# A change to a kernel

A Trainium2 kernel in Tile. Each change is traced through the code before it is run; then its result is given, and at the end why.

## The inputs

From the reference program:

~~~python
kernel_name = 'mk_xattn_ffn_d1_seqx_r2_5da952'
~~~

The reference program's inputs, by name, type and shape:

~~~text
x: float32 [16, 512, 512]
ctx_2048: float32 [16, 512, 1024]
mask_BxS2_if0: int32 [16, 512]
L0_xattn_W_in: float32 [512, 512]
L0_xattn_b_in: float32 [512]
L0_xattn_g_res: float32 [512]
L0_xattn_g_init: float32 [1024]
L0_ffn_W_r: float32 [512, 512]
L0_ffn_W_k: float32 [512, 512]
L0_ffn_W_v: float32 [512, 512]
L0_ffn_mu_r: float32 [512]
L0_ffn_mu_k: float32 [512]
~~~

## The kernel

This version passes the check below.

~~~python
import math
from contextlib import ExitStack
import numpy as np
import concourse.bass as bass
import concourse.tile as tile
from concourse import mybir
from concourse._compat import with_exitstack
F32 = mybir.dt.float32
F32R = mybir.dt.float32r
F16 = mybir.dt.float16
BF16 = mybir.dt.bfloat16
I32 = mybir.dt.int32
AF = mybir.ActivationFunctionType
ALU = mybir.AluOpType
AX = mybir.AxisListType
PSUM = bass.MemoryType.PSUM
DRAM = bass.MemoryType.DRAM
P = 128
ENGINES = ("tensor", "vector", "scalar", "gpsimd", "sync")
T = 512
D = 512
DG = 1024
NJ = 4
NC = 4
EPSILON = 0.001
BCOEF = float(np.exp(np.float32(-EPSILON)))
ADEC = -math.expm1(-EPSILON)
class InOrder:
    def __init__(self, tc):
        for name in ENGINES:
            setattr(self, name, InOrderEngine(tc, getattr(tc.nc, name)))
class InOrderEngine:
    def __init__(self, tc, engine):
        self._tc, self._engine = tc, engine
    def __getattr__(self, name):
        op = getattr(self._engine, name)
        def issue(*args, **kwargs):
            return self._tc.keep_in_program_order(op(*args, **kwargs))
        return issue
@with_exitstack
def block_kernel(
    ctx: ExitStack,
    tc: tile.TileContext,
    x: bass.AP,
    xT: bass.AP,
    cx: bass.AP,
    mask: bass.AP,
    winT: bass.AP,
    brow: bass.AP,
    ginit: bass.AP,
    wrT: bass.AP,
    wkT: bass.AP,
    wvT: bass.AP,
    cols_d: bass.AP,
    consts_d: bass.AP,
    tri_d: bass.AP,
    out: bass.AP,
):
    nc = InOrder(tc)
    NB = x.shape[0]
    cpool = ctx.enter_context(tc.tile_pool(name="cpool", bufs=1))
    wpool = ctx.enter_context(tc.tile_pool(name="wpool", bufs=1))
    xpool = ctx.enter_context(tc.tile_pool(name="xpool", bufs=3))
    rpool = ctx.enter_context(tc.tile_pool(name="rpool", bufs=2))
    apool = ctx.enter_context(tc.tile_pool(name="apool", bufs=4))
    gpool = ctx.enter_context(tc.tile_pool(name="gpool", bufs=5))
    hpool = ctx.enter_context(tc.tile_pool(name="hpool", bufs=4))
    tpool = ctx.enter_context(tc.tile_pool(name="tpool", bufs=2))
    spool = ctx.enter_context(tc.tile_pool(name="spool", bufs=3))
    dpool = ctx.enter_context(tc.tile_pool(name="dpool", bufs=3, space=DRAM))
    ps_mm = ctx.enter_context(tc.tile_pool(name="ps_mm", bufs=3, space=PSUM))
    ps_tr = ctx.enter_context(tc.tile_pool(name="ps_tr", bufs=4, space=PSUM))
    ps_c = ctx.enter_context(tc.tile_pool(name="ps_c", bufs=1, space=PSUM))
    x_of, raw_of, xh_of, mv_of, rs_of, s_of, cx_of, sq_of = ({} for _ in range(8))
    pc_of, pa_of, pk_of, pr_of, pw_of, tr_of, pm_of = ({} for _ in range(7))
    r2_of, y_of, pv_of, m_of, kr_of, ka_of, sg_of = ({} for _ in range(7))
    def load_raw(b):
        raw_of[b] = []
        for h in range(2):
            t = rpool.tile([P, 2, T], F32, tag="raw", name=f"raw{b}_{h}")
            nc.sync.dma_start(
                t, xT[b].rearrange("(p cc) t -> p cc t", cc=NC)[:, 2 * h : 2 * h + 2]
            )
            raw_of[b].append(t)
    def load_x(b):
        t = xpool.tile([P, NJ, D], F32, tag="x", name=f"x{b}")
        nc.sync.dma_start(t, x[b].rearrange("(p j) d -> p j d", j=NJ))
        x_of[b] = t
    def load_ctx(b, j):
        t = gpool.tile([P, DG], F32, tag="cx", name=f"cx{b}_{j}")
        nc.sync.dma_start(t, cx[b].rearrange("(p j) d -> p j d", j=NJ)[:, j])
        cx_of[(b, j)] = t
    tri = cpool.tile([P, P], F16, name="tri")
    ones = cpool.tile([P, P], F16, name="ones")
    consts = cpool.tile([P, 3, P], F32, name="consts")
    iota, scan_m, ident = consts[:, 0], consts[:, 1], consts[:, 2]
    b_bc = cpool.tile([P, D], F32, name="b_bc")
    g_bc = cpool.tile([P, D], F32, name="g_bc")
    cols = cpool.tile([P, 3, NC], F32, name="cols")
    g_c, mu = cols[:, 0], cols[:, 1:3]
    om = cpool.tile([P, 2, NC], F32, name="om")
    msk = cpool.tile([P, NC, NB], I32, name="msk")
    mhalf = cpool.tile([P, NJ], F32, name="mhalf")
    plug = cpool.tile([P, NB, NJ], I32, name="plug")
    wh, wl, wstage = {}, {}, {}
    def load_w(nm, src, tag):
        wstage[nm] = []
        for h in range(2):
            t = hpool.tile([P, 2, D], F32, tag=tag, name=f"ws{nm}{h}")
            for g in range(2):
                nc.sync.dma_start(t[:, g], src[:, 2 * h + g])
            wstage[nm] += [t[:, 0], t[:, 1]]
        wh[nm] = wpool.tile([P, NC, D], F32R, name=f"wh{nm}")
        wl[nm] = wpool.tile([P, NC, D], F32R, name=f"wl{nm}")
    def hi_w(nm, c):
        nc.scalar.copy(wh[nm][:, c], wstage[nm][c])
    def lo_w(nm, c, eng):
        eng.tensor_tensor(
            wl[nm][:, c], wstage[nm][c], wh[nm][:, c].bitcast(F32), ALU.subtract
        )
    def prep_wa_mean():
        gm = tpool.tile([P, NC, P], F32, tag="pv", name="gm")
        nc.vector.tensor_scalar(
            gm, g_c.unsqueeze(2).broadcast_to([P, NC, P]), 1.0 / D, None, ALU.mult
        )
        pm = ps_mm.tile([P, D], F32, tag="mm", name="pm")
        for c in range(NC):
            nc.tensor.matmul(
                pm, gm[:, c], wstage["a"][c], start=(c == 0), stop=(c == NC - 1)
            )
        pm_of["a"] = pm
    def prep_wa(c):
        w = wstage["a"][c]
        nc.vector.scalar_tensor_tensor(
            w, w, g_c[:, c : c + 1], pm_of["a"], ALU.mult, ALU.subtract
        )
        hi_w("a", c)
    hj = cpool.tile([P, 2, NC, NB], F32, name="hj")
    ohj = cpool.tile([P, NC, NB, NJ], F16, name="ohj")
    lh_of, cp_of = [], {}
    def limbs():
        lm = tpool.tile([P, NC, 3, NB], I32, tag="pv", name="lm")
        nc.vector.tensor_scalar(lm[:, :, 0], msk, 2047, None, ALU.bitwise_and)
        nc.vector.tensor_scalar(
            lm[:, :, 1], msk, 11, 2047, ALU.arith_shift_right, ALU.bitwise_and
        )
        nc.vector.tensor_scalar(lm[:, :, 2], msk, 22, None, ALU.arith_shift_right)
        lh = tpool.tile([P, NC, 3, NB], F16, tag="kr", name="lh")
        nc.vector.tensor_copy(lh, lm)
        pc = ps_c.tile([P, NC, 3, NB], F32, tag="c", name="pcum")
        for c in range(NC):
            for k in range(c + 1):
                nc.tensor.matmul(
                    pc[:, c], tri if k == c else ones, lh[:, k], start=(k == 0), stop=(k == c)
                )
        lh_of.append(pc)
    def boundaries():
        pc = lh_of.pop()
        cum = tpool.tile([P, 3, NC, NB], I32, tag="kr", name="cum")
        for w in range(3):
            nc.vector.tensor_copy(cum[:, w], pc[:, :, w])
        for w, sh in ((1, 11), (2, 22)):
            nc.vector.tensor_scalar(cum[:, w], cum[:, w], sh, None, ALU.logical_shift_left)
        neg = tpool.tile([P, NC, NB], I32, tag="sg", name="neg")
        v = cum[:, 0]
        nc.vector.memset(neg, -1)
        for t in (cum[:, 1], cum[:, 2], msk, neg):
            nc.gpsimd.tensor_tensor(v, v, t, ALU.add)
        nc.vector.tensor_scalar(neg, v, 31, T, ALU.arith_shift_right, ALU.bitwise_and)
        nc.gpsimd.tensor_tensor(v, v, neg, ALU.add)
        nc.vector.tensor_scalar(cum[:, 1], v, 2, None, ALU.arith_shift_right)
        nc.vector.tensor_scalar(cum[:, 2], v, 3, None, ALU.bitwise_and)
        nc.vector.tensor_copy(hj, cum[:, 1:3])
        nc.vector.tensor_tensor(
            ohj,
            hj[:, 1].unsqueeze(3).broadcast_to([P, NC, NB, NJ]),
            iota[:, 0:NJ].unsqueeze(1).unsqueeze(1).broadcast_to([P, NC, NB, NJ]),
            ALU.is_equal,
        )
    def make_plug(b0, n, eng):
        cp = ps_c.tile([P, n * (NJ + 1)], F32, tag="c", name=f"cp{b0}")
        cnt = cp[:, : n * NJ].rearrange("p (b j) -> p b j", j=NJ)
        pb = cp[:, n * NJ :]
        for b in range(b0, b0 + n):
            ohp = tpool.tile([P, NC, P], F16, tag="pv", name=f"ohp{b}")
            eng.tensor_tensor(
                ohp,
                hj[:, 0, :, b].unsqueeze(2).broadcast_to([P, NC, P]),
                iota.unsqueeze(1).broadcast_to([P, NC, P]),
                ALU.is_equal,
            )
            for c in range(NC):
                nc.tensor.matmul(
                    cnt[:, b - b0], ohp[:, c], ohj[:, c, b], start=(c == 0), stop=(c == NC - 1)
                )
        cp_of[b0] = cnt, pb
    def end_plug(b0, n):
        cnt, pb = cp_of.pop(b0)
        bm = spool.tile([P, n, NJ], F16, tag="bm", name=f"bm{b0}", bufs=1)
        nc.vector.tensor_scalar(bm, cnt, 1.0, None, ALU.min)
        for j in range(1, NJ):
            nc.vector.tensor_tensor(bm[:, :, j], bm[:, :, j], bm[:, :, j - 1], ALU.add)
        nc.tensor.matmul(pb, tri, bm[:, :, NJ - 1], start=True, stop=True)
        pf = spool.tile([P, n, NJ], F32, tag="pf", name=f"pf{b0}", bufs=1)
        nc.vector.tensor_tensor(pf, bm, pb.unsqueeze(2).broadcast_to([P, n, NJ]), ALU.add)
        nc.vector.tensor_scalar(pf, pf, -1.0, 0.0, ALU.add, ALU.max)
        nc.vector.tensor_copy(plug[:, b0 : b0 + n], pf)
    def x_hi(b, c, tag="xh"):
        pool = apool if tag == "xh" else hpool
        t = pool.tile([P, 2, T], F32R, tag=tag, name=f"xh{b}_{c}")
        nc.scalar.copy(t[:, 0], raw_of[b][c // 2][:, c % 2])
        xh_of[b, c] = t
    def x_lo(b, c, eng):
        t = xh_of[b, c]
        eng.tensor_tensor(
            t[:, 1], raw_of[b][c // 2][:, c % 2], t[:, 0].bitcast(F32), ALU.subtract
        )
    def stat1(b, j):
        if j == 0:
            mv_of[b] = (
                spool.tile([P, NJ, 6], F32, tag="st", name=f"st{b}"),
                spool.tile([P, NJ, 2], F32, tag="mv", name=f"mv{b}"),
            )
        st, mv = mv_of[b]
        nc.vector.bn_stats(st[:, j], x_of[b][:, j])
        nc.vector.bn_aggr(mv[:, j], st[:, j])
    def stat1_act(b):
        sm = spool.tile([P, NJ, 2], F32, tag="st", name=f"sm{b}")
        mv_of[b] = sm, spool.tile([P, NJ, 2], F32, tag="mv", name=f"mv{b}")
        for j in range(NJ):
            jk = tpool.tile([P, D], BF16, tag="junk", name=f"jm{b}_{j}", bufs=1)
            nc.scalar.activation(jk, x_of[b][:, j], AF.Copy, accum_out=sm[:, j, 0:1])
        nc.vector.tensor_scalar(sm[:, :, 1], sm[:, :, 0], -1.0 / D, None, ALU.mult)
        for j in range(NJ):
            jk = tpool.tile([P, D], BF16, tag="junk", name=f"jv{b}_{j}", bufs=1)
            nc.scalar.activation(
                jk, x_of[b][:, j], AF.Square, bias=sm[:, j, 1:2], accum_out=sm[:, j, 0:1]
            )
        nc.vector.tensor_scalar(mv_of[b][1][:, :, 1], sm[:, :, 0], 1.0 / D, None, ALU.mult)
    def stat1_end(b, dma=True):
        _, mv = mv_of.pop(b)
        rs = spool.tile([P, NJ], F32, tag="rs", name=f"rs{b}")
        nc.vector.tensor_scalar(rs, mv[:, :, 1], 1.0 + 1e-5, 1e-10, ALU.mult, ALU.add)
        nc.gpsimd.tensor_tensor(rs, rs, mhalf, ALU.pow)
        rs_of[b] = rs
        if dma:
            nc.gpsimd.dma_start(
                x_of[b], b_bc.unsqueeze(1).broadcast_to([P, NJ, D]), accum_op=ALU.add
            )
    def add_b(b, j, eng):
        eng.tensor_tensor(x_of[b][:, j], x_of[b][:, j], b_bc, ALU.add)
    def sq(b, j):
        if j == 0:
            sq_of[b] = spool.tile([P, NJ], F32, tag="sq", name=f"sq{b}")
        jk = tpool.tile([P, DG], BF16, tag="junk", name=f"jk{b}_{j}", bufs=1)
        nc.scalar.activation(jk, cx_of[b, j], AF.Square, accum_out=sq_of[b][:, j : j + 1])
    def sq_end(b):
        nc.vector.tensor_scalar(sq_of[b], sq_of[b], 1.0 / DG, 1e-5, ALU.mult, ALU.add)
        nc.gpsimd.tensor_tensor(sq_of[b], sq_of[b], mhalf, ALU.pow)
    def scan_u(b, j):
        u = cx_of[b, j][:, :D]
        nc.vector.scalar_tensor_tensor(
            u, u, sq_of[b][:, j : j + 1], g_bc, ALU.mult, ALU.mult
        )
    def scan_u2(b, j):
        u = cx_of[b, j][:, :D]
        nc.scalar.activation(u, u, AF.Copy, scale=sq_of[b][:, j : j + 1])
        nc.gpsimd.tensor_tensor(u, u, g_bc, ALU.mult)
    def scan_c(b, j):
        u = cx_of[b, j][:, :D]
        nc.vector.scalar_tensor_tensor(
            u, cx_of[b, j - 1][:, :D], ADEC, u, ALU.mult, ALU.add
        )
    def scan_mm(b):
        pc = ps_c.tile([P, D], F32, tag="c", name=f"pc{b}")
        nc.tensor.matmul(pc, scan_m, cx_of[b, NJ - 1][:, :D], start=True, stop=True)
        pc_of[b] = pc
        s_of[b] = dpool.tile([T, D], F32, tag="dr", name=f"dr{b}")
    def scan_s(b, j):
        u = cx_of[b, j][:, :D]
        nc.vector.scalar_tensor_tensor(u, pc_of[b], ADEC ** (j + 1), u, ALU.mult, ALU.add)
        nc.sync.dma_start(s_of[b].rearrange("(p j) d -> p j d", j=NJ)[:, j], u)
    def mm3(ps, lh, rh):
        n = 0
        for q, w in ((0, 0), (0, 1), (1, 0)):
            for c in range(NC):
                nc.tensor.matmul(
                    ps, lh(c, q, w), rh(c, q, w), start=(n == 0), stop=(n == 3 * NC - 1)
                )
                n += 1
    W2 = lambda nm, w: (wh, wl)[w][nm]
    def a_mm(b, j, pool=None):
        pool, tag = pool or (ps_mm, "mm")
        ps = pool.tile([P, D], F32, tag=tag, name=f"pa{b}_{j}")
        sl = slice(j * P, (j + 1) * P)
        mm3(ps, lambda c, q, w: xh_of[b, c][:, q, sl], lambda c, q, w: W2("a", w)[:, c])
        pa_of[b, j] = ps
    def a_mm4(b, banks):
        pss = []
        for j, (pool, tag) in enumerate(banks):
            pa_of[b, j] = pool.tile([P, D], F32, tag=tag, name=f"pa{b}_{j}")
            pss.append(pa_of[b, j])
        for n, (q, w) in enumerate(((0, 0), (0, 1), (1, 0))):
            for j in range(NJ):
                for c in range(NC):
                    nc.tensor.matmul(
                        pss[j],
                        xh_of[b, c][:, q, j * P : (j + 1) * P],
                        W2("a", w)[:, c],
                        start=(n == 0 and c == 0),
                        stop=(n == 2 and c == NC - 1),
                    )
    def a_end(b, j):
        xt = x_of[b][:, j]
        nc.vector.scalar_tensor_tensor(
            xt, pa_of.pop((b, j)), rs_of[b][:, j : j + 1], xt, ALU.mult, ALU.add
        )
    def gather(b, j):
        nc.gpsimd.indirect_dma_start(
            out=x_of[b][:, j],
            out_offset=None,
            in_=s_of[b],
            in_offset=bass.IndirectOffsetOnAxis(ap=plug[:, b, j : j + 1], axis=0),
            compute_op=ALU.add,
        )
    def stat2(b, j):
        st = spool.tile([P, 6], F32, tag="st2", name=f"st2{b}_{j}", bufs=4)
        mv = spool.tile([P, 2], F32, tag="mv2", name=f"mv2{b}_{j}", bufs=4)
        r = spool.tile([P, 2], F32, tag="r2", name=f"r2{b}_{j}", bufs=4)
        nc.vector.bn_stats(st, x_of[b][:, j])
        nc.vector.bn_aggr(mv, st)
        nc.vector.tensor_scalar(r[:, 0:1], mv[:, 1:2], 1e-5, None, ALU.add)
        nc.gpsimd.tensor_tensor(r[:, 0:1], r[:, 0:1], mhalf[:, 0:1], ALU.pow)
        r2_of[b, j] = (mv, r)
    def bias2(b, j):
        mv, r = r2_of[b, j]
        nc.vector.scalar_tensor_tensor(
            r[:, 1:2], mv[:, 0:1], -1.0, r[:, 0:1], ALU.mult, ALU.mult
        )
    def norm2(b, j):
        mv, r = r2_of.pop((b, j))
        y = tpool.tile([P, D], F32, tag="y", name=f"y{b}_{j}")
        nc.scalar.activation(
            y, x_of[b][:, j], AF.Identity, scale=r[:, 0:1], bias=r[:, 1:2]
        )
        y_of[b, j] = y
    def transp(b, j):
        if j == 0:
            tr_of[b] = [
                ps_tr.tile([P, T], F32, tag="tr", name=f"tr{b}_{c}") for c in range(NC)
            ]
        y = y_of.pop((b, j))
        for c in range(NC):
            nc.tensor.transpose(
                tr_of[b][c][:, j * P : (j + 1) * P], y[:, c * P : (c + 1) * P], ident
            )
    def mix_prev(b, w, c):
        pt, o = tr_of[b][c], om[:, w, c : c + 1]
        pv = tpool.tile([P, T], F32, tag="pv", name=f"pv{b}_{w}_{c}")
        nc.vector.memset(pv[:, 0:1], 0.0)
        nc.scalar.activation(pv[:, P:], pt[:, : T - P], AF.Copy, scale=o)
        nc.scalar.activation(pv[:, 1:P], pt[:, T - P : T - 1], AF.Copy, scale=o)
        pv_of[b, w, c] = pv
    def mix(b, w, c):
        pv = pv_of[b, w, c]
        nc.vector.scalar_tensor_tensor(
            pv, tr_of[b][c], mu[:, w, c : c + 1], pv, ALU.mult, ALU.add
        )
    def mix_hi(b, w, c):
        pv = pv_of[b, w, c]
        t = hpool.tile([P, 2, T], F32R, tag=f"m{w}", name=f"m{b}_{w}_{c}")
        nc.scalar.copy(t[:, 0], pv)
        m_of[b, w, c] = t
    def mix_lo(b, w, c):
        t = m_of[b, w, c]
        nc.vector.tensor_tensor(
            t[:, 1], pv_of.pop((b, w, c)), t[:, 0].bitcast(F32), ALU.subtract
        )
    def k_mm(b, d):
        ps = ps_mm.tile([P, T], F32, tag="mm", name=f"pk{b}_{d}")
        sl = slice(d * P, (d + 1) * P)
        mm3(ps, lambda c, q, w: W2("k", w)[:, c, sl], lambda c, q, w: m_of[b, 1, c][:, q])
        pk_of[b, d] = ps
    def k_relu(b, d):
        kr = tpool.tile([P, T], F32, tag="kr", name=f"kr{b}_{d}")
        nc.scalar.activation(kr, pk_of[b, d], AF.Relu)
        kr_of[b, d] = kr
    def k_sq(b, d):
        kr = kr_of[b, d]
        nc.vector.scalar_tensor_tensor(kr, pk_of.pop((b, d)), 0.0, kr, ALU.max, ALU.mult)
    def k_hi(b, d):
        kr = kr_of[b, d]
        t = hpool.tile([P, 2, T], F32R, tag="ka", name=f"ka{b}_{d}")
        nc.scalar.copy(t[:, 0], kr)
        ka_of[b, d] = t
    def k_lo(b, d, eng):
        t = ka_of[b, d]
        eng.tensor_tensor(t[:, 1], kr_of.pop((b, d)), t[:, 0].bitcast(F32), ALU.subtract)
    def r_mm(b, j):
        ps = ps_mm.tile([P, D], F32, tag="mm", name=f"pr{b}_{j}")
        sl = slice(j * P, (j + 1) * P)
        mm3(ps, lambda c, q, w: m_of[b, 0, c][:, q, sl], lambda c, q, w: W2("r", w)[:, c])
        pr_of[b, j] = ps
    def r_sig(b, j):
        sg = tpool.tile([P, D], F32, tag="sg", name=f"sg{b}_{j}")
        nc.scalar.activation(sg, pr_of.pop((b, j)), AF.Sigmoid)
        sg_of[b, j] = sg
    def v_mm(b, j):
        ps = ps_mm.tile([P, D], F32, tag="mm", name=f"pw{b}_{j}")
        sl = slice(j * P, (j + 1) * P)
        mm3(ps, lambda c, q, w: ka_of[b, c][:, q, sl], lambda c, q, w: W2("v", w)[:, c])
        pw_of[b, j] = ps
    def v_end(b, j):
        sg = sg_of.pop((b, j))
        nc.vector.tensor_tensor(sg, pw_of.pop((b, j)), sg, ALU.mult)
        nc.gpsimd.tensor_tensor(x_of[b][:, j], x_of[b][:, j], sg, ALU.add)
    def store(b, j0, j1):
        nc.sync.dma_start(
            out[b].rearrange("(p j) d -> p j d", j=NJ)[:, j0:j1], x_of[b][:, j0:j1]
        )
    def heat(n):
        ps = ps_tr.tile([P, D], F32, tag="tr", name=f"heat{n}")
        for _ in range(n):
            nc.tensor.matmul(ps, ones, hot, start=True, stop=True)
    DVE, POOL = nc.vector, nc.gpsimd
    nc.vector.memset(mhalf, -0.5)
    nc.vector.memset(ones, 1.0)
    hot = tpool.tile([P, D], F16, tag="y", name="hot")
    nc.vector.memset(hot, 0.0)
    warm = spool.tile([P, NJ], F32, tag="sq", name="warm")
    nc.scalar.activation(warm, mhalf, AF.Sigmoid)
    wsrc = {
        "a": winT.rearrange("(p cc) e -> p cc e", cc=NC),
        "k": wkT.rearrange("(cc p) e -> p cc e", p=P),
        "r": wrT.rearrange("(cc p) e -> p cc e", p=P),
        "v": wvT.rearrange("(cc p) e -> p cc e", p=P),
    }
    NA = min(3, NB)
    J = range(NJ)
    MM, TR, CC = (ps_mm, "mm"), (ps_tr, "tr"), (ps_c, "c")
    nc.scalar.dma_start(cols, cols_d)
    load_w("a", wsrc["a"], "ka")
    nc.scalar.dma_start(msk, mask)
    nc.scalar.dma_start(tri, tri_d)
    load_raw(0)
    nc.scalar.dma_start(consts, consts_d)
    for j in J:
        load_ctx(0, j)
    load_x(0)
    nc.scalar.dma_start(g_bc, ginit[0:D].partition_broadcast(P))
    nc.scalar.dma_start(b_bc, brow.partition_broadcast(P))
    load_raw(1)
    load_x(1)
    nc.vector.tensor_scalar(om, mu, -1.0, 1.0, ALU.mult, ALU.add)
    heat(9)
    limbs()
    prep_wa_mean()
    boundaries()
    for c in range(NC):
        x_hi(0, c)
        x_lo(0, c, POOL)
    for c in range(NC):
        prep_wa(c)
        if c:
            lo_w("a", c - 1, DVE)
    lo_w("a", 3, DVE)
    a_mm4(0, (MM, MM, MM, TR))
    nc.vector.tensor_scalar(g_bc, g_bc, BCOEF, None, ALU.mult)
    for j in J:
        sq(0, j)
    sq_end(0)
    for j in J:
        stat1(0, j)
        if j == 1:
            make_plug(0, min(4, NB), DVE)
    stat1_end(0, dma=False)
    for j in J:
        add_b(0, j, POOL)
    for j in J:
        scan_u(0, j)
        if j:
            scan_c(0, j)
    load_raw(2)
    for c in range(NC):
        x_hi(1, c, "m1")
        x_lo(1, c, DVE if c % 2 else POOL)
    for j in J:
        a_end(0, j)
    end_plug(0, min(4, NB))
    a_mm(1, 0, TR)
    scan_mm(0)
    for j in J:
        scan_s(0, j)
    for j in J:
        load_ctx(1, j)
    load_w("k", wsrc["k"], "ka")
    load_x(2)
    stat1_act(1)
    for j in J:
        gather(0, j)
    a_mm(1, 1, TR)
    a_mm(1, 2, TR)
    a_mm(1, 3, MM)
    stat1_end(1, dma=False)
    for c in range(NC):
        x_hi(2, c)
        x_lo(2, c, DVE if c % 2 else POOL)
    for j in J:
        add_b(1, j, DVE)
        a_end(1, j)
    a_mm(2, 0, MM)
    a_mm(2, 1, MM)
    for j in J:
        stat2(0, j)
        if j:
            bias2(0, j - 1)
            norm2(0, j - 1)
        if j == 2:
            transp(0, 0)
            transp(0, 1)
    a_mm(2, 2, MM)
    bias2(0, 3)
    norm2(0, 3)
    transp(0, 2)
    transp(0, 3)
    a_mm(2, 3, CC)
    load_w("r", wsrc["r"], "ka")
    for c in range(NC):
        hi_w("k", c)
        lo_w("k", c, POOL)
    mix_prev(0, 1, 0)
    mix(0, 1, 0)
    for c in range(NC):
        if c < 3:
            mix_prev(0, 1, c + 1)
        mix_hi(0, 1, c)
        mix_lo(0, 1, c)
        if c < 3:
            mix(0, 1, c + 1)
    for j in J:
        sq(1, j)
    sq_end(1)
    stat1_act(2)
    stat1_end(2, dma=False)
    for j in J:
        add_b(2, j, DVE)
        a_end(2, j)
    for j in J:
        scan_u2(1, j)
        if j:
            scan_c(1, j)
    load_raw(3)
    load_w("v", wsrc["v"], "ka")
    for nm in "rv":
        for c in range(NC):
            hi_w(nm, c)
            lo_w(nm, c, POOL)
    mix_prev(0, 0, 0)
    R_AT, V_AT = (8, 9, 11, 13), (10, 12, 14, 15)
    for i in range(NB):
        n1, n2, n3 = i + 1 < NB, i + 2 < NB, i + 3 < NB
        xa = n1 and i >= 2
        late = (4, 2)[i] if i < 2 else 0
        for s in range(16):
            if s < 4:
                if xa:
                    a_mm(i + 1, s)
            elif s < 8:
                k_mm(i, s - 4)
            elif s in R_AT:
                r_mm(i, R_AT.index(s))
            else:
                v_mm(i, V_AT.index(s))
            if s == 0 and i:
                v_end(i - 1, 3)
                store(i - 1, 2, 4)
                if n2:
                    load_x(i + 2)
            if xa and 1 <= s <= 4:
                a_end(i + 1, s - 1)
                gather(i + 1, s - 1)
            if s == 4 and i == 0 and n1:
                scan_mm(1)
                for j in J:
                    scan_s(1, j)
                for j in J:
                    if n2:
                        load_ctx(2, j)
            if i < 2 and n1 and s == 5:
                for j in J:
                    gather(i + 1, j)
            if s < 4:
                mix(i, 0, s)
                mix_hi(i, 0, s)
                if s < 3:
                    mix_prev(i, 0, s + 1)
                mix_lo(i, 0, s)
            if 5 <= s <= 8:
                k_relu(i, s - 5)
                k_sq(i, s - 5)
                k_hi(i, s - 5)
                k_lo(i, s - 5, DVE)
            o = 0 if xa else 3
            if n1 and 3 + o <= s <= 7 + o:
                if s > 3 + o:
                    bias2(i + 1, s - 4 - o)
                if s < 7 + o:
                    stat2(i + 1, s - 3 - o)
            o = 0 if xa else 2
            if n1 and s in (6 + o, 7 + o):
                norm2(i + 1, s - 6 - o)
            if n1 and s == 8 + o:
                transp(i + 1, 0)
                transp(i + 1, 1)
                norm2(i + 1, 2)
            if n1 and s == 9 + o:
                norm2(i + 1, 3)
            if n1 and s == 10 + o:
                transp(i + 1, 2)
                transp(i + 1, 3)
            if n2 and 3 <= s - late <= 6:
                sq(i + 2, s - late - 3)
                if s - late == 6:
                    sq_end(i + 2)
            if s - 1 in R_AT:
                r_sig(i, R_AT.index(s - 1))
            if s - 1 in V_AT:
                v_end(i, V_AT.index(s - 1))
            if n2 and i and s in (4, 7, 9):
                for j in {4: (0,), 7: (1, 2), 9: (3,)}[s]:
                    stat1(i + 2, j)
                if s == 9:
                    stat1_end(i + 2)
            t = s - late
            if n2 and t in (7, 8):
                scan_u2(i + 2, 2 * t - 14)
                scan_u2(i + 2, 2 * t - 13)
            if n2 and t in (8, 9):
                for j in ((1,), (2, 3))[t - 8]:
                    scan_c(i + 2, j)
            if n2 and t == 10:
                scan_mm(i + 2)
            if n2 and t in (10, 11):
                scan_s(i + 2, 2 * t - 20)
                scan_s(i + 2, 2 * t - 19)
                if t == 11 and n3:
                    for j in J:
                        load_ctx(i + 3, j)
            if n2 and i and 10 <= s <= 13:
                x_hi(i + 2, s - 10)
                x_lo(i + 2, s - 10, POOL)
                if s == 13 and n3:
                    load_raw(i + 3)
            if s == 14:
                store(i, 0, 2)
            o = 11 if xa else 12
            if n1 and o <= s <= o + 3:
                c = s - o
                if c == 0:
                    mix_prev(i + 1, 1, 0)
                    mix(i + 1, 1, 0)
                if c < 3:
                    mix_prev(i + 1, 1, c + 1)
                mix_hi(i + 1, 1, c)
                mix_lo(i + 1, 1, c)
                if c < 3:
                    mix(i + 1, 1, c + 1)
            if n1 and s == 15:
                mix_prev(i + 1, 0, 0)
            if s == 13 and i in (1, 4, 7):
                b0 = 4 * (i // 3 + 1)
                if b0 < NB:
                    make_plug(b0, min(4, NB - b0), DVE)
                    end_plug(b0, min(4, NB - b0))
    v_end(NB - 1, 3)
    store(NB - 1, 2, 4)
def prepare(inputs):
    A = {k: np.asarray(v) for k, v in inputs.items()}
    x = A["x"]
    NB = x.shape[0]
    c32 = np.ascontiguousarray
    q = np.arange(P)
    dlt = q[None, :] - q[:, None] - 1
    with np.errstate(under="ignore"):
        sc = np.where(dlt >= 0, np.exp(math.log(ADEC) * 4.0 * np.maximum(dlt, 0)), 0.0)
    return {
        "x": c32(x),
        "xT": c32(x.reshape(NB, P, NJ, D).transpose(0, 3, 2, 1)).reshape(NB, D, T),
        "cx": c32(A["ctx_2048"]),
        "mask": c32(A["mask_BxS2_if0"].reshape(NB, NC, P).transpose(2, 1, 0)),
        "winT": c32(A["L0_xattn_W_in"].T),
        "brow": c32(A["L0_xattn_b_in"]),
        "ginit": c32(A["L0_xattn_g_init"]),
        "wrT": c32(A["L0_ffn_W_r"].T),
        "wkT": c32(A["L0_ffn_W_k"].T),
        "wvT": c32(A["L0_ffn_W_v"].T),
        "cols_d": c32(
            np.stack(
                [
                    A["L0_xattn_g_res"].reshape(P, NC),
                    A["L0_ffn_mu_r"].reshape(NC, P).T,
                    A["L0_ffn_mu_k"].reshape(NC, P).T,
                ],
                axis=1,
            )
        ),
        "consts_d": np.stack(
            [np.tile(q.astype(np.float32), (P, 1)), sc.astype(np.float32), np.eye(P, dtype=np.float32)],
            axis=1,
        ),
        "tri_d": (q[:, None] < q[None, :]).astype(np.float16),
    }
def kernel(**inputs):
    import concourse.bacc as bacc
    from concourse.bass_utils import run_bass_kernel_spmd
    arrays = prepare(inputs)
    nc = bacc.Bacc("TRN2", target_bir_lowering=False, num_devices=1)
    args = {
        k: nc.dram_tensor(k, v.shape, mybir.dt.from_np(v.dtype), kind="ExternalInput").ap()
        for k, v in arrays.items()
    }
    o = nc.dram_tensor("out", arrays["x"].shape, F32, kind="ExternalOutput").ap()
    with tile.TileContext(nc) as tc:
        block_kernel(tc, **args, out=o)
    r = run_bass_kernel_spmd(nc, [arrays], core_ids=[0])
    return r.results[0]["out"]
~~~

## The check

Each version is built for the chip and then run in the instruction-level simulator with its race detector on. The run must end, and the outputs must be finite and agree with the reference within bounds. A version can fail by a data race, a semaphore race, a deadlock, NaN or inf, wrong values, a read of memory that it has not written, or a refusal by the build. The simulator fills memory that was never written with NaN and refuses most reads of bytes that still belong to an earlier tile. Tile gives a tile its slot at its first write; tiles of one tag take their slots in the order in which the code first writes them, while other ready work may be reordered; a deadlock over slots is found when the kernel is built. The race detector takes semaphore waits and drains, with what follows from them, as order. Queue order serves between TensorE's matmuls and transposes, except in the row-tile case below; on another engine it does not order a compute instruction's write after an earlier compute instruction's read, whatever the distance. It also counts as data races, when nothing orders them, two engines on one PSUM bank and 32-partition quadrant, reads included; two matmuls from different row tiles of one tiling mode into one bank and quadrant; and two Pool instructions in which different Q7 cores both read or both write the same 16 partitions, the cores being counted from each operand's start partition. A wait on an engine's compute instruction covers its earlier compute instructions. Most reads of SBUF or PSUM bytes last written under another tensor's name are refused, padding included.

## Change 1, to the kernel above

~~~diff
--- before.py
+++ after.py
@@ -118,17 +118,16 @@
         eng.tensor_tensor(
             wl[nm][:, c], wstage[nm][c], wh[nm][:, c].bitcast(F32), ALU.subtract
         )
-    def prep_wa_mean():
-        gm = tpool.tile([P, NC, P], F32, tag="pv", name="gm")
+    def mean_g():
+        pm_of["g"] = tpool.tile([P, NC, P], F32, tag="pv", name="gm")
         nc.vector.tensor_scalar(
-            gm, g_c.unsqueeze(2).broadcast_to([P, NC, P]), 1.0 / D, None, ALU.mult
-        )
-        pm = ps_mm.tile([P, D], F32, tag="mm", name="pm")
-        for c in range(NC):
-            nc.tensor.matmul(
-                pm, gm[:, c], wstage["a"][c], start=(c == 0), stop=(c == NC - 1)
-            )
-        pm_of["a"] = pm
+            pm_of["g"], g_c.unsqueeze(2).broadcast_to([P, NC, P]), 1.0 / D, None, ALU.mult
+        )
+        pm_of["a"] = ps_mm.tile([P, D], F32, tag="mm", name="pm")
+    def mean_w(c):
+        nc.tensor.matmul(
+            pm_of["a"], pm_of["g"][:, c], wstage["a"][c], start=(c == 0), stop=(c == NC - 1)
+        )
     def prep_wa(c):
         w = wstage["a"][c]
         nc.vector.scalar_tensor_tensor(
@@ -231,12 +230,14 @@
             jk = tpool.tile([P, D], BF16, tag="junk", name=f"jm{b}_{j}", bufs=1)
             nc.scalar.activation(jk, x_of[b][:, j], AF.Copy, accum_out=sm[:, j, 0:1])
         nc.vector.tensor_scalar(sm[:, :, 1], sm[:, :, 0], -1.0 / D, None, ALU.mult)
+    def stat1_act2(b):
+        sm, mv = mv_of[b]
         for j in range(NJ):
             jk = tpool.tile([P, D], BF16, tag="junk", name=f"jv{b}_{j}", bufs=1)
             nc.scalar.activation(
                 jk, x_of[b][:, j], AF.Square, bias=sm[:, j, 1:2], accum_out=sm[:, j, 0:1]
             )
-        nc.vector.tensor_scalar(mv_of[b][1][:, :, 1], sm[:, :, 0], 1.0 / D, None, ALU.mult)
+        nc.vector.tensor_scalar(mv[:, :, 1], sm[:, :, 0], 1.0 / D, None, ALU.mult)
     def stat1_end(b, dma=True):
         _, mv = mv_of.pop(b)
         rs = spool.tile([P, NJ], F32, tag="rs", name=f"rs{b}")
@@ -244,9 +245,11 @@
         nc.gpsimd.tensor_tensor(rs, rs, mhalf, ALU.pow)
         rs_of[b] = rs
         if dma:
-            nc.gpsimd.dma_start(
-                x_of[b], b_bc.unsqueeze(1).broadcast_to([P, NJ, D]), accum_op=ALU.add
-            )
+            add_b_dma(b)
+    def add_b_dma(b):
+        nc.gpsimd.dma_start(
+            x_of[b], b_bc.unsqueeze(1).broadcast_to([P, NJ, D]), accum_op=ALU.add
+        )
     def add_b(b, j, eng):
         eng.tensor_tensor(x_of[b][:, j], x_of[b][:, j], b_bc, ALU.add)
     def sq(b, j):
@@ -257,6 +260,10 @@
     def sq_end(b):
         nc.vector.tensor_scalar(sq_of[b], sq_of[b], 1.0 / DG, 1e-5, ALU.mult, ALU.add)
         nc.gpsimd.tensor_tensor(sq_of[b], sq_of[b], mhalf, ALU.pow)
+    def sq_end1(b, j):
+        r = sq_of[b][:, j : j + 1]
+        nc.vector.tensor_scalar(r, r, 1.0 / DG, 1e-5, ALU.mult, ALU.add)
+        nc.gpsimd.tensor_tensor(r, r, mhalf[:, 0:1], ALU.pow)
     def scan_u(b, j):
         u = cx_of[b, j][:, :D]
         nc.vector.scalar_tensor_tensor(
@@ -295,21 +302,19 @@
         sl = slice(j * P, (j + 1) * P)
         mm3(ps, lambda c, q, w: xh_of[b, c][:, q, sl], lambda c, q, w: W2("a", w)[:, c])
         pa_of[b, j] = ps
-    def a_mm4(b, banks):
-        pss = []
-        for j, (pool, tag) in enumerate(banks):
+    def a_pass(b, js, n, banks=()):
+        for j, (pool, tag) in zip(js, banks):
             pa_of[b, j] = pool.tile([P, D], F32, tag=tag, name=f"pa{b}_{j}")
-            pss.append(pa_of[b, j])
-        for n, (q, w) in enumerate(((0, 0), (0, 1), (1, 0))):
-            for j in range(NJ):
-                for c in range(NC):
-                    nc.tensor.matmul(
-                        pss[j],
-                        xh_of[b, c][:, q, j * P : (j + 1) * P],
-                        W2("a", w)[:, c],
-                        start=(n == 0 and c == 0),
-                        stop=(n == 2 and c == NC - 1),
-                    )
+        q, w = ((0, 0), (0, 1), (1, 0))[n]
+        for c in range(NC):
+            for j in js:
+                nc.tensor.matmul(
+                    pa_of[b, j],
+                    xh_of[b, c][:, q, j * P : (j + 1) * P],
+                    W2("a", w)[:, c],
+                    start=(n == 0 and c == 0),
+                    stop=(n == 2 and c == NC - 1),
+                )
     def a_end(b, j):
         xt = x_of[b][:, j]
         nc.vector.scalar_tensor_tensor(
@@ -438,129 +443,131 @@
     NA = min(3, NB)
     J = range(NJ)
     MM, TR, CC = (ps_mm, "mm"), (ps_tr, "tr"), (ps_c, "c")
-    nc.scalar.dma_start(cols, cols_d)
+    def mix_step(b, w, c):
+        if c == 0:
+            mix_prev(b, w, 0)
+            mix(b, w, 0)
+        if c < 3:
+            mix_prev(b, w, c + 1)
+        mix_hi(b, w, c)
+        mix_lo(b, w, c)
+        if c < 3:
+            mix(b, w, c + 1)
+    nc.sync.dma_start(cols, cols_d)
+    nc.scalar.dma_start(msk, mask)
     load_w("a", wsrc["a"], "ka")
-    nc.scalar.dma_start(msk, mask)
     nc.scalar.dma_start(tri, tri_d)
     load_raw(0)
     nc.scalar.dma_start(consts, consts_d)
     for j in J:
         load_ctx(0, j)
+    nc.scalar.dma_start(g_bc, ginit[0:D].partition_broadcast(P))
+    load_raw(1)
     load_x(0)
-    nc.scalar.dma_start(g_bc, ginit[0:D].partition_broadcast(P))
-    nc.scalar.dma_start(b_bc, brow.partition_broadcast(P))
-    load_raw(1)
     load_x(1)
+    nc.sync.dma_start(b_bc, brow.partition_broadcast(P))
+    load_raw(2)
+    heat(3)
+    mean_g()
     nc.vector.tensor_scalar(om, mu, -1.0, 1.0, ALU.mult, ALU.add)
-    heat(9)
+    mean_w(0)
+    mean_w(1)
     limbs()
-    prep_wa_mean()
+    mean_w(2)
+    mean_w(3)
     boundaries()
     for c in range(NC):
         x_hi(0, c)
         x_lo(0, c, POOL)
     for c in range(NC):
         prep_wa(c)
-        if c:
-            lo_w("a", c - 1, DVE)
-    lo_w("a", 3, DVE)
-    a_mm4(0, (MM, MM, MM, TR))
+    for c in range(NC):
+        lo_w("a", c, DVE)
+    a_pass(0, J, 0, (MM, MM, MM, TR))
+    make_plug(0, 1, DVE)
+    a_pass(0, J, 1)
+    end_plug(0, 1)
+    a_pass(0, J, 2)
     nc.vector.tensor_scalar(g_bc, g_bc, BCOEF, None, ALU.mult)
     for j in J:
         sq(0, j)
-    sq_end(0)
-    for j in J:
-        stat1(0, j)
-        if j == 1:
-            make_plug(0, min(4, NB), DVE)
-    stat1_end(0, dma=False)
-    for j in J:
-        add_b(0, j, POOL)
-    for j in J:
+        sq_end1(0, j)
         scan_u(0, j)
         if j:
             scan_c(0, j)
-    load_raw(2)
     for c in range(NC):
         x_hi(1, c, "m1")
-        x_lo(1, c, DVE if c % 2 else POOL)
-    for j in J:
+        x_lo(1, c, POOL)
+    a_pass(1, (0, 1), 0, (TR, TR))
+    a_pass(1, (0, 1), 1)
+    for j in J:
+        stat1(0, j)
+    stat1_end(0, dma=False)
+    scan_mm(0)
+    a_pass(1, (0, 1), 2)
+    for j in J:
+        scan_s(0, j)
+    stat1_act(1)
+    stat1_act2(1)
+    stat1_end(1, dma=False)
+    for j in J:
+        add_b(0, j, POOL)
         a_end(0, j)
-    end_plug(0, min(4, NB))
-    a_mm(1, 0, TR)
-    scan_mm(0)
-    for j in J:
-        scan_s(0, j)
-    for j in J:
-        load_ctx(1, j)
     load_w("k", wsrc["k"], "ka")
-    load_x(2)
-    stat1_act(1)
     for j in J:
         gather(0, j)
-    a_mm(1, 1, TR)
     a_mm(1, 2, TR)
     a_mm(1, 3, MM)
-    stat1_end(1, dma=False)
     for c in range(NC):
         x_hi(2, c)
-        x_lo(2, c, DVE if c % 2 else POOL)
-    for j in J:
-        add_b(1, j, DVE)
+        x_lo(2, c, DVE if c < 2 else POOL)
+    for j in J:
+        load_ctx(1, j)
+    load_x(2)
+    load_w("r", wsrc["r"], "ka")
+    for j in J[:3]:
         a_end(1, j)
     a_mm(2, 0, MM)
-    a_mm(2, 1, MM)
     for j in J:
         stat2(0, j)
         if j:
             bias2(0, j - 1)
             norm2(0, j - 1)
         if j == 2:
+            a_mm(2, 1, MM)
             transp(0, 0)
             transp(0, 1)
+    a_end(1, 3)
     a_mm(2, 2, MM)
     bias2(0, 3)
     norm2(0, 3)
     transp(0, 2)
     transp(0, 3)
     a_mm(2, 3, CC)
-    load_w("r", wsrc["r"], "ka")
     for c in range(NC):
         hi_w("k", c)
         lo_w("k", c, POOL)
-    mix_prev(0, 1, 0)
-    mix(0, 1, 0)
     for c in range(NC):
-        if c < 3:
-            mix_prev(0, 1, c + 1)
-        mix_hi(0, 1, c)
-        mix_lo(0, 1, c)
-        if c < 3:
-            mix(0, 1, c + 1)
+        mix_step(0, 1, c)
     for j in J:
         sq(1, j)
     sq_end(1)
     stat1_act(2)
+    stat1_act2(2)
     stat1_end(2, dma=False)
     for j in J:
-        add_b(2, j, DVE)
         a_end(2, j)
-    for j in J:
-        scan_u2(1, j)
-        if j:
-            scan_c(1, j)
     load_raw(3)
     load_w("v", wsrc["v"], "ka")
-    for nm in "rv":
-        for c in range(NC):
-            hi_w(nm, c)
-            lo_w(nm, c, POOL)
-    mix_prev(0, 0, 0)
+    for c in range(NC):
+        hi_w("r", c)
+        lo_w("r", c, POOL)
+    MIXK = {1: 12, 2: 30, 3: 45}
+    SCAN = {1: -6, 2: 12, 3: 24}
     R_AT, V_AT = (8, 9, 11, 13), (10, 12, 14, 15)
     for i in range(NB):
         n1, n2, n3 = i + 1 < NB, i + 2 < NB, i + 3 < NB
         xa = n1 and i >= 2
-        late = (4, 2)[i] if i < 2 else 0
         for s in range(16):
             if s < 4:
                 if xa:
@@ -571,6 +578,9 @@
                 r_mm(i, R_AT.index(s))
             else:
                 v_mm(i, V_AT.index(s))
+            if i == 0 and s == 0 and n1:
+                make_plug(1, min(3, NB - 1), DVE)
+                end_plug(1, min(3, NB - 1))
             if s == 0 and i:
                 v_end(i - 1, 3)
                 store(i - 1, 2, 4)
@@ -578,35 +588,32 @@
                     load_x(i + 2)
             if xa and 1 <= s <= 4:
                 a_end(i + 1, s - 1)
-                gather(i + 1, s - 1)
-            if s == 4 and i == 0 and n1:
-                scan_mm(1)
-                for j in J:
-                    scan_s(1, j)
-                for j in J:
-                    if n2:
-                        load_ctx(2, j)
-            if i < 2 and n1 and s == 5:
+            g = 4 if i == 2 else 1
+            if xa and g <= s <= g + 3:
+                gather(i + 1, s - g)
+            if i == 0 and s == 4:
+                for c in range(NC):
+                    hi_w("v", c)
+                    lo_w("v", c, POOL)
+            if i < 2 and n1 and s == (6, 8)[i]:
+                add_b_dma(i + 1)
                 for j in J:
                     gather(i + 1, j)
-            if s < 4:
-                mix(i, 0, s)
-                mix_hi(i, 0, s)
-                if s < 3:
-                    mix_prev(i, 0, s + 1)
-                mix_lo(i, 0, s)
+            t = s - {2: 2, 3: 1}.get(i, 0)
+            if 0 <= t < 4:
+                mix_step(i, 0, t)
             if 5 <= s <= 8:
                 k_relu(i, s - 5)
                 k_sq(i, s - 5)
                 k_hi(i, s - 5)
                 k_lo(i, s - 5, DVE)
-            o = 0 if xa else 3
+            o = (4, 6, 2)[i] if i < 3 else 0
             if n1 and 3 + o <= s <= 7 + o:
                 if s > 3 + o:
                     bias2(i + 1, s - 4 - o)
                 if s < 7 + o:
                     stat2(i + 1, s - 3 - o)
-            o = 0 if xa else 2
+            o = (2, 4, 2)[i] if i < 3 else 0
             if n1 and s in (6 + o, 7 + o):
                 norm2(i + 1, s - 6 - o)
             if n1 and s == 8 + o:
@@ -618,10 +625,6 @@
             if n1 and s == 10 + o:
                 transp(i + 1, 2)
                 transp(i + 1, 3)
-            if n2 and 3 <= s - late <= 6:
-                sq(i + 2, s - late - 3)
-                if s - late == 6:
-                    sq_end(i + 2)
             if s - 1 in R_AT:
                 r_sig(i, R_AT.index(s - 1))
             if s - 1 in V_AT:
@@ -631,21 +634,26 @@
                     stat1(i + 2, j)
                 if s == 9:
                     stat1_end(i + 2)
-            t = s - late
-            if n2 and t in (7, 8):
-                scan_u2(i + 2, 2 * t - 14)
-                scan_u2(i + 2, 2 * t - 13)
-            if n2 and t in (8, 9):
-                for j in ((1,), (2, 3))[t - 8]:
-                    scan_c(i + 2, j)
-            if n2 and t == 10:
-                scan_mm(i + 2)
-            if n2 and t in (10, 11):
-                scan_s(i + 2, 2 * t - 20)
-                scan_s(i + 2, 2 * t - 19)
-                if t == 11 and n3:
-                    for j in J:
-                        load_ctx(i + 3, j)
+            for b in range(1, NB):
+                t = 16 * i + s - SCAN.get(b, 16 * (b - 2))
+                if 3 <= t <= 6 and b > 1:
+                    sq(b, t - 3)
+                    if t == 6:
+                        sq_end(b)
+                if t in (7, 8):
+                    scan_u2(b, 2 * t - 14)
+                    scan_u2(b, 2 * t - 13)
+                if t in (8, 9):
+                    for j in ((1,), (2, 3))[t - 8]:
+                        scan_c(b, j)
+                if t == 10:
+                    scan_mm(b)
+                if t in (10, 11):
+                    scan_s(b, 2 * t - 20)
+                    scan_s(b, 2 * t - 19)
+                    if t == 11 and b + 1 < NB:
+                        for j in J:
+                            load_ctx(b + 1, j)
             if n2 and i and 10 <= s <= 13:
                 x_hi(i + 2, s - 10)
                 x_lo(i + 2, s - 10, POOL)
@@ -653,20 +661,10 @@
                     load_raw(i + 3)
             if s == 14:
                 store(i, 0, 2)
-            o = 11 if xa else 12
-            if n1 and o <= s <= o + 3:
-                c = s - o
-                if c == 0:
-                    mix_prev(i + 1, 1, 0)
-                    mix(i + 1, 1, 0)
-                if c < 3:
-                    mix_prev(i + 1, 1, c + 1)
-                mix_hi(i + 1, 1, c)
-                mix_lo(i + 1, 1, c)
-                if c < 3:
-                    mix(i + 1, 1, c + 1)
-            if n1 and s == 15:
-                mix_prev(i + 1, 0, 0)
+            for b in range(1, NB):
+                t = 16 * i + s - MIXK.get(b, 16 * (b - 1) + 11)
+                if 0 <= t < 4:
+                    mix_step(b, 1, t)
             if s == 13 and i in (1, 4, 7):
                 b0 = 4 * (i // 3 + 1)
                 if b0 < NB:
~~~

### Trace

1. Hunks in order.
- `prep_wa_mean` becomes `mean_g` plus `mean_w(c)`: tag "pv" (`gm`), one "mm" bank (`pm`).
- `stat1_act` is split; `stat1_act2` does the squares. Tags "st", "mv", "junk".
- `add_b_dma` is factored out (SWDGE accumulate into x).
- `sq_end1`: a [P,1] form of `sq_end`.
- `a_mm4` becomes `a_pass(b, js, n, banks)`, c outside and j inside.
- Prologue: DMA order, `heat(3)`, a plug for batch 0 alone, `a_pass` for batch 1 with two tiles in "tr", the bias of batches 1 and 2 left for later, w="v" preparation moved into the loop.
- Main loop: `MIXK`, `SCAN`, moved gathers and stat2/norm2/transp offsets, `mix_step`.

2. `mean_w`: does anything overwrite a weight first? `gm` is written by DVE in `mean_g`, `pm` first by `mean_w(0)` with start. `prep_wa` overwrites `wstage["a"]` in place, but all four `mean_w` are traced before it. `gm` and `lm` fill the two "pv" slots; the next "pv" tile is `ohp0`, after both have had their last reader. The `limbs` matmuls between `mean_w(1)` and `mean_w(2)` write the "c" bank, so the open group in `pm` keeps its bits: the Trainium skill's PSUM page limits a start's clear to one 2 KiB bank and the written quadrants.

3. `stat1_act2` takes `sm, mv = mv_of[b]` before `stat1_end` pops it. Its biases come from `sm[:, j, 1:2]`, written by the tensor_scalar ending `stat1_act`. Both calls appear for b=1 and b=2, before any change to x by `a_end`.

4. `sq_end1(0, j)`: column j is written by `accum_out` of `sq(0, j)`, then DVE, then the Pool pow, then `scan_u`. `g_bc` is scaled on DVE before the first `scan_u`. Shapes agree, [P,1] with `mhalf[:, 0:1]`.

5. `a_pass` banks. "mm" has 3 slots: pm, pa0_0, pa0_1, then pa0_2 on pm's slot after `prep_wa(3)`; DVE's `prep_wa` needs no later PE work. "tr" has 4: heat, pa0_3, pa1_0, pa1_1, then pa1_2 on heat's slot. The starts are `n == 0 and c == 0`, one group per bank, and later passes omit `banks`, so the same tiles continue. Do plug matmuls disturb this? They lie in "c". `make_plug(0,1)`: cp is [P,5], cnt is columns 0..3, pb is column 4; DVE's `bm` read of cnt precedes the pb matmul through bm itself.

6. Can the split plug deadlock? PE order is pass 0, cnt, pass 1, pb, pass 2. Pass 1 needs wl, made by `lo_w` on DVE before `make_plug`. pb needs bm from DVE, which needs cnt. Pass 2 needs `x_lo(0)` on Pool, which needs only the boundary adds and raw0. No cycle.

7. Sync queue. `load_raw(1)` needs both "raw" slots (bufs=2, two tiles per batch) from batch 0: `x_hi(0)`, `x_lo(0)`. Those need nothing behind it on sync: cols, wa, raw0 come before; msk, tri and consts are on the scalar queue. `load_x(0)`, `load_x(1)`, b_bc then go. `load_raw(2)` blocks until `x_lo(1)`; before that, ACT runs `sq(0, j)` (cx0, loaded earlier) and `x_hi(1)`; Pool runs `sq_end1`. x0 is ahead of it. The first sync work behind is `scan_s(0)`, which `x_lo(1)` does not need. Closed.

8. "ka" staging, 4 slots: a0 a1 k0 k1, then r on a's, v on k's. `load_w("v")` follows `lo_w("k")`. In the loop `k_hi(0, 0)` at s=5 needs r's slots (readers traced before the loop), and `k_hi(0, 2)` at s=7 needs v's: `hi_w("v", c)` and `lo_w` stand at s=4. The first `v_mm` is at s=10, after wh/wl of v. Closed.

9. Rest of the prologue. pa1_3, pa2_0, pa2_1 take the slots of pa0_0..2, read by `a_end(0, j)` beforehand. pa2_2 needs pa1_3 back: `a_end(1, 3)` stands just before `a_mm(2, 2)`. The four tr0 tiles need pa0_3, pa1_0..2: `a_end(1, j)` for `J[:3]` comes first. pa2_3 in "c" follows `scan_s(0)`, and `a_end(2, 3)` frees it before `make_plug(1, 3)` at i=0, s=0. With j=2, y tiles 0 and 1 are consumed before norm2(0,2).

10. Scans. b=1: t=7 at s=1, scan_mm at s=4, scan_s at s=4,5, then load_ctx(2). b=2: sq starts at 15, scan_s at 22,23 (i=1, s=6,7), load_ctx(3). b=3: sq at 27, scan_s at 34,35 (i=2, s=2,3), load_ctx(4). b=4: sq(4,0) also at 35, but the b loop visits 3 first, so `cx_of[4, 0]` exists. From then on scan_s falls at s=10,11, two trips before the batch. Gathers: b=1 at i=0 s=6, b=2 at i=1 s=8, b=3 at i=2 s=4..7, b=4 at i=3 s=1: all after their scan_s. The "c" bank: cp4 at 29 and cp8 at 77 fall outside every scan_mm..scan_s span.

11. stat2 to mix. i=0: stat2(1,0) at s=7, bias2 and norm2 from s=8, transp at 10 and 12, mix at 12. i=1: stat2 at 9..12, norm2(2,0) at s=10 after bias2(2,0) in the same trip, transp at 12 and 14, `MIXK` 30 is s=14, later in the body. i=2: stat2 from s=5, one after its gather; transp at 10, 12; mix at 45, s=13. i=3: transp 8, 10; mix at 11. tr reuse: w=0 mixing ends by s=5.

12. "pv" (2 slots) in the loop. Do w=1 and w=0 overlap? b=2: w=1 finishes at i=2 s=1, w=0 starts at s=2. b=3: finishes at i=3 s=0, w=0 starts at s=1. `mix_step` holds at most two and, for c < 3, leaves one. At i=4 s=13 an `ohp` uses the other slot in turn. k_mm at s=4 has its m1 tiles; r_mm at s=8 has m0.

13. `add_b_dma(i+1)` followed at once by gathers into the same x: is the order only the Pool queue's? The Trainium skill's DMA page says queue order does not order dependent DMAs; the gather writes `x_of[b][:, j]`, which the accumulate also writes, so Tile's tracked dependency puts a wait there. For b=1 and 2 this replaces the removed `add_b`, once each; b=0 keeps `add_b(0, j, POOL)`, b≥3 `stat1_end`. Statistics of 1 and 2 read x before any bias, so values hold.

14. Weighing: no name is read before it is written, each slot has its release traced earlier, apart from the "raw" slots closed in step 7, and accumulations keep their banks. The riskiest new access is the gather directly behind the bias DMA, closed by both naming `x_of[b]` as output. The forecast is that it passes.

Verdict before the run: it passes the check (chance of passing: 83 in 100).

### Result

The version passed the check.

## Why change 1 passed

A near version deadlocked:

~~~text
DeadlockException: Deadlock detected!
Tile pv3_0_1_2063 (needed by I-2065, InstActivation from kernel.py::38) is waiting for a slot of tag 'pv' of pool 'tpool' (bufs=2); all of that tag's slots are held by pv3_0_0_2058, pv3_1_3_2032.
Tile pa4_3_2124 (needed by I-2125, InstMatmult from kernel.py::38) is waiting for a slot of tag 'mm' of pool 'ps_mm' (bufs=3); all of that tag's slots are held by pa4_0_2040, pa4_1_2074, pa4_2_2099.
If the tiles on a line above must be live at the same time, raise bufs= for their tag or give some of them another tag.
  line 721, in kernel: with tile.TileContext(nc) as tc:
~~~

From that version to this one:

~~~diff
--- before.py
+++ after.py
@@ -600,5 +600,5 @@
                 for j in J:
                     gather(i + 1, j)
-            t = s - (2 if i == 2 else 0)
+            t = s - {2: 2, 3: 1}.get(i, 0)
             if 0 <= t < 4:
                 mix_step(i, 0, t)
~~~

The place most easily broken is the two-slot "pv" tag where `mix_step(3, 1, 3)` and batch 3's w=0 mixing meet. `MIXK` puts b=3 at 45, so `mix_step(3, 1, t)` runs at 45 to 48, and t=3 falls at i=3, s=0. `pv3_1_3` was created a trip earlier by `mix_prev(b, w, c + 1)` and is released only by `mix_lo(3, 1, 3)`.

In the near version, `t = s - (2 if i == 2 else 0)` gives t=0 at i=3, s=0. That `mix_step(i, 0, t)` stands above the `MIXK` loop in the body. `pv3_0_0` takes one slot and `pv3_0_1` wants the other, while `mix_hi` and `mix_lo` for `pv3_0_0`, and all of `mix_step(3, 1, 3)`, come later in program order. The message names these holders: `pv3_0_0_2058, pv3_1_3_2032`. The `pa4_3` line is likely a consequence, since `a_end(4, ...)` queues on the vector engine behind the blocked mixing.

Here `{2: 2, 3: 1}` starts w=0 at s=1, one trip after s=0 has released `pv3_1_3`. The rule: tiles of a tag get slots in the code order of their first writes (the section "The check"), and a slot is free only after its tile's last use, here its last reader. No program was built from the near version, so nothing reaches a chip.

The trace in hindsight. Step 12 decided it: it finds that b=3's w=1 mixing "finishes at i=3 s=0, w=0 starts at s=1", which is the separation that the near version lacked; step 14 named another access as the riskiest.

Step 6 is false in "needs only the boundary adds and raw0": `x_lo` also reads `t[:, 0]`, written by `x_hi` on ScalarE. The conclusion of no cycle stands, since `x_hi(0, c)` needs only raw0 and its tile's slot.

The result settles, at the build, the slot doubts of steps 5, 8, 9 and 12 and, in the simulator, the DMA-then-gather order of step 13. Step 13's wait rests on Tile's tracked dependencies; the printed code shows no wait.

To carry over. When a software-pipelined loop shifts one stage's trip, list which tiles of each small tag are held across that trip, and check that the earlier stage's last reader is written before the new stage asks for its second slot, the order inside the loop body included.
